# Gated delta-rule layer, then softmax attention and an eight-expert mixture

A Trainium2 kernel in raw Bass, and a series of changes to it. Each change is traced through the code, then its result is given.

Every engine runs its own queue and takes the batches in order: `gdn(i, ...)` builds the chunked delta-rule layer of batch i, and at named milestones `beside` slips in the FFN steps of the batch before, in the fixed order of `FFN_STEPS`. `pe` fills eight PSUM banks by the table of `bank_uses`, `act` and `dve` empty them, `pool` does powers, multiplies and block set-up, and `sp` moves `xin` in and `moe` out. `Gam` is a shared buffer: `X`, `Dg`, `Eb`, `XB`, `T1`, `R`, `W`, `O` and `yT` are views of parts of it used at different times. Order between engines comes only from counted semaphores; a `Signal` with `per` increments a batch turns count k of batch i into the threshold i * per + k.

## The inputs

The reference program's inputs, by name, type and shape:

~~~text
L0_attn_x: float32 [32, 256, 128]
L0_attn_Wq: float32 [128, 1024]
L0_attn_Wk: float32 [128, 1024]
L0_attn_Wv: float32 [128, 1024]
L0_attn_Wg: float32 [128, 1024]
L0_attn_Wo: float32 [1024, 128]
L0_attn_bw: float32 [128, 16]
L0_attn_bb: float32 [16]
L0_attn_gkw: float32 [128, 16]
L0_attn_gkb: float32 [16]
L0_attn_qcw: float32 [1024, 1, 4]
L0_attn_qcb: float32 [1024]
L0_attn_kcw: float32 [1024, 1, 4]
L0_attn_kcb: float32 [1024]
L0_attn_vcw: float32 [1024, 1, 4]
L0_attn_vcb: float32 [1024]
L0_attn_A_log: float32 [16]
L0_attn_D_param: float32 [16]
L0_attn_dt_bias: float32 [16]
L0_attn_onorm_w: float32 [64]
L0_ffn_ln1_g: float32 [128]
L0_ffn_ln1_b: float32 [128]
L0_ffn_ln2_g: float32 [128]
L0_ffn_ln2_b: float32 [128]
L0_ffn_Wq: float32 [128, 128]
L0_ffn_Wk: float32 [128, 128]
L0_ffn_Wv: float32 [128, 128]
L0_ffn_Wo: float32 [128, 128]
L0_ffn_Wg: float32 [128, 8]
L0_ffn_W1: float32 [8, 128, 512]
L0_ffn_b1: float32 [8, 512]
L0_ffn_W2: float32 [8, 512, 128]
L0_ffn_b2: float32 [8, 128]
~~~

## The kernel

This version passes the check below. Parts that the changes do not touch are left out, as marked.

~~~python
from contextlib import ExitStack
import numpy as np
import concourse.bass as bass
from concourse import mybir
F32 = mybir.dt.float32
BF16 = mybir.dt.bfloat16
ALU = mybir.AluOpType
ACT = mybir.ActivationFunctionType
AX = mybir.AxisListType
P = 128
T = 256
NT = T // P
HID = 128
H = 16
DH = 64
CH = H * DH
NC = CH // P
KT = 4
PAD = KT - 1
NU = NT * H
FH = 16
FD = HID // FH
NE = 8
FF = 512
NF = FF // P
SB = 32
GW = P + 1
EPS_NORM = 1e-6
EPS_LN = 1e-5
NCONV = 3 * NC // 2
NS = 3
ROW6 = 6 * FD
SPLIT_Q = (0, 0, 1, 0, 2, 1)
SPLIT_K = (0, 1, 0, 2, 0, 1)
class Signal:
    def __init__(self, sem, per):
        self.sem, self.per = sem, per
    def at(self, i, k):
        if isinstance(i, tuple):
            return i[0] * self.per + (k - i[1] * self.per)
        return i * self.per + k
def bank_uses():
# ... lines 43 to 48 left out
    for h in range(H):
        g += [(("alpha", h), h % 2, "v_Gam", h + 1), (("kk", h), 2 + h % 2, "v_NP", h + 1)]
    g += [(("kT", half), half, "v_Kt", 2 + half) for half in range(2)]
    g += [(("join1", half), 2 + half, "a_T1", half + 1) for half in range(2)]
    g += [(("join2", half), half, "a_Z", 2) for half in range(2)]
    for t in range(NT):
        for half in range(2):
            g += [(("top", t, half), half, "a_W", 4 * t + half + 1),
                  (("cross", t, half), 2 + half, "v_R", 4 * t + half + 1),
                  (("low", t, half), half, "a_W", 4 * t + half + 3)]
        if not t:
            g += [("S", 4, "a_S", 1)]
# ... lines 61 to 67 left out
    f += [(("max", h), 5 + h % 3, "v_mx", h + 1) for h in range(FH)]
    f += [(("mrow", c), 5 + c % 3, "v_mrow", 1 if c == 0 else NC // 2) for c in range(NC // 2)]
    f += [(("st", h), 5 + h % 2, "a_pT", h + 1) for h in range(FH)]
    f += [(("pv", half), 7, "a_ctx9", half + 1) for half in range(2)]
    f += [(("ctx", t), 5 + t, "v_ctx", 2 * t + 2) for t in range(NT)]
    f += [("ctxT", 7, "a_ctxT", 1), ("fWo", 5, "v_x2", 1), ("mT", 6, "a_hT", 2), ("router", 7, "v_lg", 2),
          ("wT", 5, "v_wT", 1), ("b2", 6, "v_moe", 1)]
    for e in range(NE):
# ... lines 76 to 78 left out
FFN_STEPS = ([(step, 0) for step in ("norm", "silu", "y")] + [("yT", t) for t in range(NT)]
             + [(step, 0) for step in ("Wo", "ln", "hT", "fqk", "fv")] + [("rep", c) for c in range(NC)]
             + [("max", h) for h in range(FH)] + [("mrow", m) for m in range(NC // 2)]
             + [("att", h) for h in range(FH + 1)]
             + [("ctx", t) for t in range(NT)] + [(step, 0) for step in ("ctxT", "fWo", "mT", "router", "wT", "b2")]
             + [("expert", e) for e in range(NE + 1)])
BESIDE = {("conv", 0): ("norm", 0), ("conv", 1): ("silu", 0), ("conv", 2): ("y", 0), ("conv", 3): ("yT", 1),
          ("conv", 4): ("Wo", 0), ("conv", 5): ("ln", 0), ("conv", 7): ("hT", 0), ("conv", 8): ("fqk", 0),
          ("conv", 9): ("fv", 0), ("conv", 11): ("rep", 0)}
BESIDE.update({("head", h): ("rep", h // 2) for h in range(2, H)})
BESIDE["kT"] = ("max", 3)
BESIDE.update({("block", r): ("max", 4 + r) for r in range(12)})
BESIDE.update({("block", 13): ("mrow", NC // 2 - 1)})
BESIDE["block", SB - 2] = ("ctxT", 0)
BESIDE.update({"join": ("fWo", 0), ("top", 0): ("mT", 0), ("cross", 0): ("router", 0), ("low", 0): ("wT", 0),
               "S": ("expert", 1), ("o", 0): ("expert", 3), ("top", 1): ("expert", 4), ("cross", 1): ("expert", 5),
               ("low", 1): ("expert", 6), ("o", 1): ("expert", 8)})
def beside(ffn, j):
    taken = [0]
    def upto(milestone):
        if milestone is None or milestone in BESIDE:
            end = len(FFN_STEPS) if milestone is None else FFN_STEPS.index(BESIDE[milestone]) + 1
            for step, n in FFN_STEPS[taken[0]:end]:
                ffn(j, step, n)
            taken[0] = max(taken[0], end)
    return upto
def alone(milestone):
    pass
OWN_SIGNAL = {"sums", ("pv", 0), ("pv", 1)}
def program(nc, a, out):
    B = a["x"].shape[0]
    table = bank_uses()
    signals = {}
    with ExitStack() as ctx:
        def sb(name, shape, dt=F32):
            return ctx.enter_context(nc.sbuf_tensor(name, shape, dt))
        def signal(name, per):
            signals[name] = Signal(ctx.enter_context(nc.semaphore(name)), per)
            return signals[name]
        def sem(name):
            return ctx.enter_context(nc.semaphore(name))
        banks = [ctx.enter_context(nc.psum_tensor(f"bank{b}", [P, 512], F32)) for b in range(8)]
# ... lines 121 to 132 left out
        def begun(i, k):
            return k > 0 or not (isinstance(i, int) and i == 0)
        def carry_waits(eng):
            eng.sem_inc(passed, 1)
        def bank(use):
            return banks[bank_of[use]]
        def full_at(i, use):
            return bank_full[bank_of[use]], Signal(None, full_per[bank_of[use]]).at(i, filled[use])
        def emptied(use):
            name, k = before[use]
            return signals[name], k + 10 ** 6 - signals[name].per if k < 0 else k
        def reused(i, use):
            return begun(i, emptied(use)[1])
        def free_at(i, use):
            sig, k = emptied(use)
            return sig.sem, sig.at(i, k)
        def full(use):
            return bank_full[bank_of[use]]
# ... lines 151 to 204 left out
        GT = sb("GT", [H, GW])
        Gc = sb("Gc", [P, 2, H])
        QK = sb("QK", [P, NC, 2, T])
# ... lines 208 to 213 left out
        V = sb("V", [P, NT, H, DH])
        Gam = sb("Gam", [P, H, NT * GW])
        NP = sb("NP", [P, NU, 2, P])
        tmpb = sb("tmpb", [P, SB * SB // 4])
        Z = sb("Z", [P, NU, 2 * SB])
        Kt = sb("Kt", [P, H, DH])
        S = sb("S", [P, NC, DH])
        ms = sb("ms", [P, NT, H])
        def over(tile, n, shape):
            letters = "abcd"[:len(tile.shape) - 1]
            flat = tile[:].rearrange(f"p {' '.join(letters)} -> p ({' '.join(letters)})")
            size = int(np.prod(shape))
            names = "uvw"[:len(shape)]
            return flat[:, 1024 * n:1024 * n + size].rearrange(
                f"p ({' '.join(names)}) -> p {' '.join(names)}", **dict(zip(names, shape)))
        Dg = over(Gam, 0, [SB, NU])
        Eb = over(Gam, 1, [SB, SB])
        X = over(Gam, 2, [SB, SB])
        XB = over(Gam, 3, [SB, NU])
        O = [over(Gam, 0, [H, DH]), over(Gam, 3, [H, DH])]
        yT = [over(Gam, 1, [NC, P]), over(Gam, 2, [NC, P])]
        T1 = over(Gam, 0, [NU, SB])
        R = over(Gam, 1, [H, DH])
        W = over(Gam, 2, [H, DH])
# ... lines 238 to 280 left out
        def v9_tile():
            return v9[:, 0:NT * FH * (FD + 1)].rearrange("p (t h d) -> p t h d", t=NT, h=FH)
# ... lines 283 to 311 left out
        p_blk = signal("p_blk", 4)
        v_blk = signal("v_blk", 1 + 2 * (SB - 1) + 5)
        a_T1 = signal("a_T1", 2)
        a_Z = signal("a_Z", 2)
        v_Kt = signal("v_Kt", 3)
        a_W = signal("a_W", 8)
        v_R = signal("v_R", 6)
# ... lines 319 to 355 left out
        def batches(eng, gdn, ffn):
            gdn(0, alone)
            if B > 1:
                gdn(1, beside(ffn, 0))
            if B > 2:
                with eng.Fori(2, B) as i:
                    gdn(i, beside(ffn, (i, 1)))
            beside(ffn, B - 1)(None)
        block = ctx.enter_context(nc.Block())
        stage = NP[:, :, :, :].rearrange("p u a b -> p (u a b)")
        n_q = NS * NC * P
# ... lines 367 to 382 left out
                 (fW[:, 0, :], a["fWq"]), (fW[:, 1, :], a["fWk"]), (fW[:, 2, :], a["fWv"]), (fW[:, 3, :], a["fWo"]),
                 (ln_gb[:, 0:1], a["ln1_g"]), (ln_gb[:, 1:2], a["ln1_b"]),
                 (ln_gb[:, 2:3], a["ln2_g"]), (ln_gb[:, 3:4], a["ln2_b"]),
                 (Wr[:], a["fWg"]), (W1[:], a["W1"].rearrange("e d f -> d e f")), (b1[:], a["b1"]),
                 (W2[:], a["W2"].rearrange("e (c p) d -> p e c d", p=P)), (b2[:], a["b2"])]
        def bc(ap, n):
            sh = list(ap.shape)
            return ap.unsqueeze(len(sh)).to_broadcast(sh + [n])
        def x_rows(i):
            return a["x"][bass.ds(i, 1)].rearrange("a (t p) d -> p (a t) d", p=P)
        def out_rows(i):
            return out[bass.ds(i, 1)].rearrange("a (t p) d -> p (a t) d", p=P)
        HALF = [slice(0, 8), slice(8, 16)]
        PARITY = [slice(0, H, 2), slice(1, H, 2)]
        ROWS = [slice(SB * q, SB * q + SB) for q in range(P // SB)]
        TOK = [slice(t * P, t * P + P) for t in range(NT)]
        def head_rows_of(h):
            return slice((h % 2) * DH, (h % 2) * DH + DH)
        def pair(tile):
            return tile[:].rearrange("p (a t) -> p a t", a=2)
        def by_head(tile):
            return tile[:].rearrange("p (h d) -> p h d", h=8)
        def by_unit(tile):
            return tile[:].rearrange("p (u s) -> p u s", u=16)
        @block.sync
        def _(sp):
            for dst, src in loads:
                sp.dma_start(dst, src).then_inc(loaded, 16)
            sp.dma_start(xin[:], x_rows(0)).then_inc(x_in.sem, 16)
            def load(i, following):
                sp.wait_ge(p_x1.sem, p_x1.at(i, 1))
                sp.dma_start(xin[:], x_rows(following)).then_inc(x_in.sem, 16)
            def store(i, which):
                sp.wait_ge(v_moe.sem, v_moe.at(i, v_moe.per))
                sp.dma_start(out_rows(which), moe[:]).then_inc(out_stored.sem, 16)
# ... lines 418 to 426 left out
            sp.wait_ge(out_stored.sem, out_stored.at(B, 0))
        @block.gpsimd
        def _(pool):
            g = nc.gpsimd
# ... lines 431 to 437 left out
            g.memset(GT[:], 1.0).then_inc(pool_consts, 1)
            pool.wait_ge(pool_consts, 8)
            pool.wait_ge(loaded, 16 * len(loads))
            def root(i, t):
                pool.wait_ge(v_ms.sem, v_ms.at(i, 3 * t + 3))
                g.tensor_tensor(fo[:, t, :], ms[:, t, :], neg_half[:, 0:1].to_broadcast([P, H]), ALU.pow)\
                    .then_inc(p_f.sem, 1)
            def normalise(j, t):
                pool.wait_ge(p_f.sem, p_f.at(j, t + 1))
                g.tensor_tensor(O[t], O[t], bc(fo[:, t, :], DH), ALU.mult).then_inc(p_on.sem, 1)
                pool.wait_ge(p_on.sem, p_on.at(j, 2 * t + 1))
                g.tensor_tensor(O[t], O[t], onorm[:].unsqueeze(1).to_broadcast([P, H, DH]), ALU.mult)\
                    .then_inc(p_on.sem, 1)
            def gdn(i, meanwhile):
                pool.wait_ge(v_ln.sem, v_ln.at(i, 3))
                g.tensor_tensor(rstd[:], mv[:, :, 1], neg_half[:, 0:1].to_broadcast([P, NT]),
                                ALU.pow).then_inc(p_rstd.sem, 1)
                for c in range(NC):
                    meanwhile(("conv", c))
                    b = c % 2
                    pool.wait_ge(a_silu.sem, a_silu.at(i, c + 1))
                    if begun(i, c - 1):
                        pool.wait_ge(sums_done.sem, sums_done.at(i, c - 1))
                    g.tensor_tensor(sq[:, b, 2, :], qs[:, b, 0, :], qs[:, b, 1, :], ALU.mult).then_inc(p_sq.sem, 1)
                    if begun(i, c - 1):
                        pool.wait_ge(v_QK.sem, v_QK.at(i, c - 1))
                    g.tensor_tensor(qc[:, b], qs[:, b], cos[:].unsqueeze(1).to_broadcast([P, 2, T]),
                                    ALU.mult).then_inc(p_rope.sem, 1)
                    pool.wait_ge(v_rot.sem, v_rot.at(i, c + 1))
                    g.tensor_tensor(rot[:, b], rot[:, b], sin[:].unsqueeze(1).to_broadcast([P, 2, T]),
                                    ALU.mult).then_inc(p_rope.sem, 1)
                meanwhile(("conv", NC))
                pool.wait_ge(v_sum.sem, v_sum.at(i, 2))
                g.tensor_tensor(nrm[:], sk[:, :, 1, :], half_c[:, 0:1].unsqueeze(1).to_broadcast([P, NT, H]),
                                ALU.pow).then_inc(p_nrm.sem, 1)
                pool.wait_ge(v_Kt.sem, v_Kt.at(i, 1))
                carry_waits(pool)
                g.memset(X, 0.0).then_inc(p_blk.sem, 1)
                pool.wait_ge(p_blk.sem, p_blk.at(i, 1))
                carry_waits(pool)
                g.memset(X.rearrange("p t c -> p (t c)")[:, ::SB + 1], 1.0).then_inc(p_blk.sem, 1)
                for q in (2, 3):
                    pool.wait_ge(p_blk.sem, p_blk.at(i, q))
                    carry_waits(pool)
                    g.tensor_copy(Dg[ROWS[q]], NP[ROWS[q], :, 1, ROWS[q]].rearrange("p u t -> p t u"))\
                        .then_inc(p_blk.sem, 1)
                meanwhile(("block", SB - 2))
                meanwhile("join")
                pool.wait_ge(p_blk.sem, p_blk.at(i, 4))
                pool.wait_ge(v_sum.sem, v_sum.at(i, 6))
                pool.wait_ge(a_T1.sem, a_T1.at(i, 2))
                g.tensor_tensor(Dv[:], V[:, 0], bc(dd[:, 0, :], DH), ALU.mult).then_inc(p_Dv.sem, 1)
                meanwhile("S")
                for half in range(2):
                    pool.wait_ge(v_R.sem, v_R.at(i, 3 + half))
                    g.tensor_tensor(R[:, PARITY[half], :], V[:, 1, PARITY[half], :], R[:, PARITY[half], :],
                                    ALU.subtract).then_inc(p_R1.sem, 1)
                pool.wait_ge(v_O.sem, v_O.at(i, 2))
                g.tensor_tensor(Dv[:], V[:, 1], bc(dd[:, 1, :], DH), ALU.mult).then_inc(p_Dv.sem, 1)
                pool.wait_ge(p_Dv.sem, p_Dv.at(i, 2))
                for half in range(2):
                    pool.wait_ge(v_QS.sem, v_QS.at(i, half + 1))
                    g.tensor_tensor(Dv[:, PARITY[half], :], Dv[:, PARITY[half], :], Kt[:, PARITY[half], :],
                                    ALU.add).then_inc(p_Dv.sem, 1)
                if begun(i, 0):
                    pool.wait_ge(v_moe.sem, v_moe.at((i, 1), 1))
                carry_waits(pool)
                g.tensor_copy(x1[:], xin[:]).then_inc(p_x1.sem, 1)
                for t in range(NT):
                    root(i, t)
                    if t == 0:
                        normalise(i, t)
                meanwhile(None)
            def ffn(j, step, n):
                if step == "norm":
                    normalise(j, 1)
                elif step in ("ln", "fWo"):
                    for k in (0, 1) if step == "ln" else (2,):
                        pool.wait_ge(f_ln.sem, f_ln.at(j, 5 * k + 3))
                        g.tensor_tensor(frstd[:], fmv[:, :, 1], neg_half[:, 0:1].to_broadcast([P, NT]),
                                        ALU.pow).then_inc(fp_rstd.sem, 1)
                elif step == "b2":
                    g.tensor_tensor(x1[:], x1[:], x2[:], ALU.add).then_inc(p_xs.sem, 1)
            batches(pool, gdn, ffn)
        @block.scalar
        def _(act):
            s = nc.scalar
# ... lines 525 to 533 left out
            def first_tap(i, n):
                use = ("qk", n) if n < NC else ("v", n - NC)
                which = ((0, n), (1, n)) if n < NC else ((2, 2 * (n - NC)), (2, 2 * (n - NC) + 1))
                act.wait_ge(*full_at(i, use))
                ps = pair(bank(use))
# ... lines 539 to 546 left out
            def silu(i, n):
                act.wait_ge(v_conv.sem, v_conv.at(i, 6 * (n + 1)))
                if n < NC:
                    if begun(i, 2 * n - 3):
                        act.wait_ge(p_rope.sem, p_rope.at(i, 2 * n - 3))
                    if begun(i, n - 1):
                        act.wait_ge(v_rot.sem, v_rot.at(i, n - 1))
                    s.activation(qs[:, n % 2], acc[:, n % 2], ACT.Silu).then_inc(a_silu.sem, 1)
                    act.wait_ge(a_silu.sem, a_silu.at(i, n + 1))
                    if begun(i, n - 1):
                        act.wait_ge(sums_done.sem, sums_done.at(i, n - 1))
                    s.activation(sq[:, n % 2, 0:2, :], qs[:, n % 2], ACT.Square).then_inc(a_sq.sem, 1)
                else:
                    m = n - NC
                    s.activation(vs[:, 2 * m:2 * m + 2, :], acc[:, n % 2], ACT.Silu).then_inc(a_silu.sem, 1)
            def square(i, t):
                act.wait_ge(v_O.sem, v_O.at(i, 2 * t + 2))
                s.activation(squares[t], O[t], ACT.Square).then_inc(a_osq.sem, 1)
            def gdn(i, meanwhile):
# ... lines 566 to 568 left out
                act.wait_ge(v_gate.sem, v_gate.at(i, 3))
                s.activation(eabs[:], nabs[:], ACT.Exp).then_inc(a_gate.sem, 1)
                s.activation(emin[:], zmin[:], ACT.Exp).then_inc(a_gate.sem, 1)
                for n in range(NCONV + 1):
                    if n < NCONV:
                        first_tap(i, n)
                    if n == 1:
                        act.wait_ge(v_gate.sem, v_gate.at(i, 20))
                        s.activation(alpha[:], lpp[:], ACT.Exp).then_inc(a_gate.sem, 1)
                    if n >= 1:
                        silu(i, n - 1)
                    meanwhile(("conv", n))
                meanwhile(("head", H - 1))
                act.wait_ge(v_Kt.sem, v_Kt.at(i, 1))
                for q in (0, 1):
                    s.copy(Dg[ROWS[q]], NP[ROWS[q], :, 1, ROWS[q]].rearrange("p u t -> p t u")).then_inc(a_diag.sem, 1)
                meanwhile(("block", SB - 2))
                for half in range(2):
                    act.wait_ge(*full_at(i, ("join1", half)))
                    ps = bank(("join1", half))
                    for q in (1, 3):
                        ins = s.copy(T1[ROWS[q], 16 * half:16 * half + 16, :], by_unit(ps)[ROWS[q]])
                    ins.then_inc(a_T1.sem, 1)
                for half in range(2):
                    act.wait_ge(*full_at(i, ("join2", half)))
                    ps = bank(("join2", half))
                    for q in (0, 2):
                        ins = s.mul(Z[ROWS[q], 16 * half:16 * half + 16, SB:2 * SB], by_unit(ps)[ROWS[q]], -1.0)
                    ins.then_inc(a_Z.sem, 1)
                meanwhile("join")
                for t in range(NT):
                    for what, rows in (("top", slice(0, DH)), ("low", slice(DH, P))):
                        for half in range(2):
                            act.wait_ge(*full_at(i, (what, t, half)))
                            ps = bank((what, t, half))
                            if t:
                                act.wait_ge(*full_at(i, ("o", 0, 1)))
                            s.copy(W[rows, HALF[half], :], by_head(ps)[rows]).then_inc(a_W.sem, 1)
                        if t and what == "low":
                            square(i, 0)
                        meanwhile((what, t))
                        if what == "top":
                            meanwhile(("cross", t))
                    if t == 0:
                        act.wait_ge(*full_at(i, "S"))
                        ps = bank("S")
                        s.copy(S[:], by_head(ps)).then_inc(a_S.sem, 1)
                        meanwhile("S")
                        meanwhile(("o", 0))
                meanwhile(("o", 1))
                square(i, 1)
                for t in range(NT):
                    for half in range(2):
                        act.wait_ge(*full_at(i, ("g", t, half)))
                        s.copy(V[:, t, HALF[half], :], by_head(bank(("g", t, half)))).then_inc(a_g.sem, 1)
                meanwhile(None)
            def context(j, half):
                act.wait_ge(pv_done.sem, pv_done.at(j, 2 * half + 2))
                s.copy(ctx9[:, 2 * half:2 * half + 2, :], pair(bank(("pv", half)))).then_inc(a_ctx9.sem, 1)
            def ffn(j, step, n):
                if step == "silu":
                    for t in range(NT):
# ... lines 631 to 655 left out
                elif step == "ctx" and n == 0:
                    context(j, 1)
                elif step == "ctxT":
                    act.wait_ge(*full_at(j, "ctxT"))
                    s.copy(ctxT[:], bank("ctxT")[:, 0:T]).then_inc(a_ctxT.sem, 1)
                elif step == "mT":
                    act.wait_ge(*full_at(j, "mT"))
# ... lines 663 to 678 left out
            batches(act, gdn, ffn)
        @block.tensor
        def _(pe):
            mm = nc.tensor.matmul
            def product(out_, lhsT, rhs, first=True, last=True):
                return mm(out_, lhsT, rhs, start=first, stop=last)
            def turn(out_, in_, n=P):
                return nc.tensor.transpose(out_, in_, ident[0:n, 0:n])
# ... lines 687 to 689 left out
            def sums(i, c):
                if c == 0 and reused(i, "sums"):
                    pe.wait_ge(*free_at(i, "sums"))
                ps = bank("sums")
                dst = ps[:, 0:NT * 3 * H].rearrange("p (t a h) -> p t a h", t=NT, a=3)
                pe.wait_ge(a_sq.sem, a_sq.at(i, c + 1))
                pe.wait_ge(p_sq.sem, p_sq.at(i, c + 1))
                for t in range(NT):
                    for kind in range(3):
                        ins = product(dst[:, t, kind, 2 * c:2 * c + 2], sq[:, c % 2, kind, TOK[t]], head_rows[:])
                ins.then_inc(sums_done.sem, 1)
            def gdn(i, meanwhile):
# ... lines 702 to 715 left out
                for n in range(NCONV + 2):
# ... lines 717 to 724 left out
                    if n == 6:
# ... lines 726 to 728 left out
                        ps = bank("GT")
                        carry_waits(pe)
                        turn(ps[:, 0:H], GT[:, 1:GW], H)
                        turn(ps[:, H:2 * H], GT[:, 0:P], H).then_inc(full("GT"), 1)
                    if n < NCONV:
                        use = ("qk", n) if n < NC else ("v", n - NC)
                        which = ((0, n), (1, n)) if n < NC else ((2, 2 * (n - NC)), (2, 2 * (n - NC) + 1))
                        if reused(i, use):
                            pe.wait_ge(*free_at(i, use))
# ... lines 738 to 753 left out
                for h in range(H):
# ... lines 755 to 768 left out
                    ins.then_inc(full(("kk", h)), 1)
                    meanwhile(("head", h))
                for half in range(2):
                    if reused(i, ("kT", half)):
# ... lines 773 to 777 left out
                meanwhile("kT")
                meanwhile(("block", SB - 2))
                pe.wait_ge(v_blk.sem, v_blk.at(i, v_blk.per))
                for half in range(2):
                    if reused(i, ("join1", half)):
                        pe.wait_ge(*free_at(i, ("join1", half)))
                    ps = bank(("join1", half))
                    carry_waits(pe)
                    for u in range(16):
                        for q in (0, 2):
                            ins = product(by_unit(ps)[ROWS[q + 1], u, :], NP[ROWS[q], 16 * half + u, 1, ROWS[q + 1]],
                                          XB[ROWS[q], :, 16 * half + u])
                    ins.then_inc(full(("join1", half)), 1)
                for half in range(2):
                    if reused(i, ("join2", half)):
                        pe.wait_ge(*free_at(i, ("join2", half)))
                    ps = bank(("join2", half))
                    pe.wait_ge(a_T1.sem, a_T1.at(i, half + 1))
                    carry_waits(pe)
                    for u in range(16):
                        for q in (0, 2):
                            ins = product(by_unit(ps)[ROWS[q], u, :], T1[ROWS[q + 1], 16 * half + u, :],
                                          Z[ROWS[q + 1], 16 * half + u, SB:2 * SB])
                    ins.then_inc(full(("join2", half)), 1)
                meanwhile("join")
                pe.wait_ge(v_V.sem, v_V.at(i, 4))
                top, low = slice(0, DH), slice(DH, P)
                for t in range(NT):
                    right = V[:, 0] if t == 0 else R[:]
                    for half in range(2):
                        if reused(i, ("top", t, half)):
                            pe.wait_ge(*free_at(i, ("top", t, half)))
                        ps = bank(("top", t, half))
                        if t:
                            pe.wait_ge(p_R1.sem, p_R1.at(i, 2))
                        carry_waits(pe)
                        for k in range(8):
                            h = 8 * half + k
                            ins = product(by_head(ps)[top, k, :], Z[top, t * H + h, :], right[top, h, :])
                        ins.then_inc(full(("top", t, half)), 1)
                    meanwhile(("top", t))
                    for half in range(2):
                        if reused(i, ("cross", t, half)):
                            pe.wait_ge(*free_at(i, ("cross", t, half)))
                        ps = bank(("cross", t, half))
                        pe.wait_ge(a_W.sem, a_W.at(i, 4 * t + half + 1))
                        carry_waits(pe)
                        for k in range(8):
                            h = 8 * half + k
                            ins = product(by_head(ps)[low, k, :], NP[top, t * H + h, 1, DH:P], W[top, h, :])
                        ins.then_inc(full(("cross", t, half)), 1)
                    meanwhile(("cross", t))
                    for half in range(2):
                        if reused(i, ("low", t, half)):
                            pe.wait_ge(*free_at(i, ("low", t, half)))
                        ps = bank(("low", t, half))
                        pe.wait_ge(v_R.sem, v_R.at(i, 4 * t + half + 1))
                        carry_waits(pe)
                        for k in range(8):
                            h = 8 * half + k
                            ins = product(by_head(ps)[low, k, :], Z[low, t * H + h, :], R[low, h, :])
                        ins.then_inc(full(("low", t, half)), 1)
                    meanwhile(("low", t))
                    if t == 0:
                        if reused(i, "S"):
                            pe.wait_ge(*free_at(i, "S"))
                        ps = bank("S")
                        pe.wait_ge(v_Kt.sem, v_Kt.at(i, 3))
                        pe.wait_ge(a_W.sem, a_W.at(i, 4))
                        for h in range(H):
                            ins = product(by_head(ps)[head_rows_of(h), h // 2, :], Kt[:, h, :], W[:, h, :])
                        ins.then_inc(full("S"), 1)
                        for what, kind in (("KS", 1), ("QS", 0)):
                            for half in range(2):
                                pe.wait_ge(a_S.sem, a_S.at(i, 1))
                                if reused(i, (what, half)):
                                    pe.wait_ge(*free_at(i, (what, half)))
                                ps = bank((what, half))
                                for k in range(8):
                                    h = 2 * k + half
                                    ins = product(by_head(ps)[:, k, :], QK[head_rows_of(h), h // 2, kind, TOK[1]],
                                                  S[head_rows_of(h), h // 2, :])
                                ins.then_inc(full((what, half)), 1)
                        meanwhile("S")
                    for half in range(2):
# ... lines 863 to 879 left out
            def ffn(j, step, n):
                use = (step, n) if step in ("rep", "max", "mrow", "ctx") else step
                if step in ("Wo", "hT", "fqk", "fv", "rep", "max", "mrow", "ctx", "ctxT", "fWo", "mT", "router",
                            "wT", "b2"):
                    if reused(j, use):
# ... lines 885 to 963 left out
                elif step == "ctxT":
                    pe.wait_ge(v_ctx.sem, v_ctx.at(j, 2 * NT))
                    for t in range(NT):
                        ins = turn(ps[:, TOK[t]], ctxn[:, t, :])
                    ins.then_inc(full("ctxT"), 1)
                elif step == "fWo":
                    pe.wait_ge(a_ctxT.sem, a_ctxT.at(j, 1))
# ... lines 971 to 1015 left out
        def _(dve):
# ... lines 1017 to 1022 left out
            def layer_norm(i, x_, st, mv_, rs, out_, sig, k, rsig, rk):
# ... lines 1024 to 1026 left out
                dve.wait_ge(sig.sem, sig.at(i, k + 1))
                carry_waits(dve)
                for t in range(NT):
                    ins = v.bn_aggr(mv_[:, t, :], st[:, t, :])
# ... lines 1031 to 1104 left out
            def mean_square(i, t):
                dve.wait_ge(a_osq.sem, a_osq.at(i, t + 1))
                v.tensor_reduce(ms[:, t, :], squares[t], AX.X, ALU.add).then_inc(v_ms.sem, 1)
                dve.wait_ge(v_ms.sem, v_ms.at(i, 3 * t + 1))
                v.scalar_tensor_tensor(ms[:, t, :], sk[:, t, 0, :], DH * EPS_NORM, ms[:, t, :], ALU.mult, ALU.add)\
                    .then_inc(v_ms.sem, 1)
                dve.wait_ge(v_ms.sem, v_ms.at(i, 3 * t + 2))
                v.tensor_scalar(ms[:, t, :], ms[:, t, :], 1.0 / DH, None, ALU.mult).then_inc(v_ms.sem, 1)
            def gdn(i, meanwhile):
# ... lines 1114 to 1124 left out
                for n in range(NCONV + 1):
# ... lines 1126 to 1137 left out
                    if 1 <= n <= NC:
                        c = n - 1
                        dve.wait_ge(a_silu.sem, a_silu.at(i, c + 1))
                        if begun(i, c - 1):
                            dve.wait_ge(v_QK.sem, v_QK.at(i, c - 1))
                        carry_waits(dve)
                        v.stream_shuffle(rot[:, c % 2], qs[:, c % 2], swap).then_inc(v_rot.sem, 1)
                    if 2 <= n <= NC + 1:
# ... lines 1146 to 1156 left out
                for h in range(H + 1):
# ... lines 1158 to 1162 left out
                    if h >= 1:
# ... lines 1164 to 1171 left out
                        ins.then_inc(v_NP.sem, 1)
                    meanwhile(("head", h))
                v.tensor_tensor(fac[:], es[:, 0, :], Gam[:, :, P], ALU.mult).then_inc(v_Kt.sem, 1)
                dve.wait_ge(v_Kt.sem, v_Kt.at(i, 1))
                for half in range(2):
                    dve.wait_ge(*full_at(i, ("kT", half)))
                    ps = bank(("kT", half))
                    v.tensor_tensor(Kt[:, HALF[half], :], by_head(ps), bc(fac[:, HALF[half]], DH), ALU.mult)\
                        .then_inc(v_Kt.sem, 1)
                meanwhile("kT")
                dve.wait_ge(a_diag.sem, a_diag.at(i, 2))
                dve.wait_ge(p_blk.sem, p_blk.at(i, 4))
                v.transpose(Eb[:], Dg[:]).then_inc(v_blk.sem, 1)
                for r in range(SB - 1):
                    n, w = SB - 1 - r, r + 1
                    dve.wait_ge(v_blk.sem, v_blk.at(i, 1 + 2 * r))
                    tmp_ = tmpb[:, 0:n * w].rearrange("p (a b) -> p a b", a=n)
                    v.tensor_tensor(tmp_, Eb[:, r + 1:, r:r + 1].to_broadcast([P, n, w]),
                                    X[:, r:r + 1, 0:w].to_broadcast([P, n, w]), ALU.mult).then_inc(v_blk.sem, 1)
                    dve.wait_ge(v_blk.sem, v_blk.at(i, 2 + 2 * r))
                    v.tensor_tensor(X[:, r + 1:, 0:w], X[:, r + 1:, 0:w], tmp_, ALU.subtract).then_inc(v_blk.sem, 1)
                    meanwhile(("block", r))
                dve.wait_ge(v_blk.sem, v_blk.at(i, 1 + 2 * (SB - 1)))
                v.transpose(XB[:], X[:].rearrange("p t c -> p c t")).then_inc(v_blk.sem, 1)
                for q in range(4):
                    off = SB * (q % 2)
                    v.transpose(Z[ROWS[q], :, off:off + SB].rearrange("p u t -> p t u"), X[ROWS[q]])\
                        .then_inc(v_blk.sem, 1)
                low = slice(DH, P)
                for t in range(NT):
                    meanwhile("join" if t == 0 else ("o", 0))
                    meanwhile(("top", t))
                    right = V[:, 0] if t == 0 else R[:]
                    for half in range(2):
                        dve.wait_ge(*full_at(i, ("cross", t, half)))
                        ps = bank(("cross", t, half))
                        if t:
                            dve.wait_ge(p_R1.sem, p_R1.at(i, 2))
                        v.tensor_tensor(R[low, HALF[half], :], right[low, HALF[half], :], by_head(ps)[low],
                                        ALU.subtract).then_inc(v_R.sem, 1)
                    if t:
                        mean_square(i, 0)
                    meanwhile(("cross", t))
                    meanwhile(("low", t))
                    if t == 0:
                        for half in range(2):
                            dve.wait_ge(*full_at(i, ("KS", half)))
                            ps = bank(("KS", half))
                            v.tensor_tensor(R[:, PARITY[half], :], by_head(ps), bc(Gc[:, 0, PARITY[half]], DH), ALU.mult)\
                                .then_inc(v_R.sem, 1)
                        for half in range(2):
                            dve.wait_ge(*full_at(i, ("QS", half)))
                            ps = bank(("QS", half))
                            v.tensor_tensor(Kt[:, PARITY[half], :], by_head(ps), bc(Gc[:, 1, PARITY[half]], DH), ALU.mult)\
                                .then_inc(v_QS.sem, 1)
                        meanwhile("S")
                    for half in range(2):
                        dve.wait_ge(*full_at(i, ("o", t, half)))
                        ps = bank(("o", t, half))
                        dve.wait_ge(p_Dv.sem, p_Dv.at(i, 1 if t == 0 else 4))
                        v.tensor_tensor(O[t][:, HALF[half], :], by_head(ps), Dv[:, HALF[half], :], ALU.add)\
                            .then_inc(v_O.sem, 1)
# ... lines 1234 to 1351 left out
def tables():
# ... lines 1353 to 1377 left out
    c["c_earlier"] = np.tile((np.arange(NE)[None, :] < np.arange(NE)[:, None]).reshape(1, -1), (P, 1))
    return {k: np.ascontiguousarray(x, dtype=np.float32) for k, x in c.items()}
def kernel(**inputs):
# ... lines 1381 to 1398 left out
    for k, v in arrays.items():
        v = np.ascontiguousarray(v)
        feed[f"in_{k}"] = v
        args[k] = nc.dram_tensor(f"in_{k}", v.shape, mybir.dt.from_np(v.dtype), kind="ExternalInput").ap()
    out = nc.dram_tensor("out", x["L0_attn_x"].shape, F32, kind="ExternalOutput").ap()
# ... lines 1404 to 1407 left out
~~~

## The check

Each version is built for the chip and then run in the instruction-level simulator with its race detector on. The run must end, and the outputs must be finite and agree with the reference within bounds. A version can fail by a data race (a PSUM bank conflict among them), a semaphore race, a deadlock, NaN or inf, wrong values, a read of memory that it has not written, or a refusal by the build. The simulator fills memory that was never written with NaN and refuses most reads of bytes that still belong to an earlier tile.

## Change 1, to the kernel above

~~~diff
--- before.py
+++ after.py
@@ -392,6 +392,7 @@
             return a["x"][bass.ds(i, 1)].rearrange("a (t p) d -> p (a t) d", p=P)
         def out_rows(i):
             return out[bass.ds(i, 1)].rearrange("a (t p) d -> p (a t) d", p=P)
+        QUARTERS = (4, 8, 12, 16)
         HALF = [slice(0, 8), slice(8, 16)]
         PARITY = [slice(0, H, 2), slice(1, H, 2)]
         ROWS = [slice(SB * q, SB * q + SB) for q in range(P // SB)]
@@ -470,7 +471,7 @@
                 pool.wait_ge(v_sum.sem, v_sum.at(i, 2))
                 g.tensor_tensor(nrm[:], sk[:, :, 1, :], half_c[:, 0:1].unsqueeze(1).to_broadcast([P, NT, H]),
                                 ALU.pow).then_inc(p_nrm.sem, 1)
-                pool.wait_ge(v_Kt.sem, v_Kt.at(i, 1))
+                pool.wait_ge(v_Kt.sem, v_Kt.at(i, 3))
                 carry_waits(pool)
                 g.memset(X, 0.0).then_inc(p_blk.sem, 1)
                 pool.wait_ge(p_blk.sem, p_blk.at(i, 1))
~~~

The change adds an unused tuple `QUARTERS` and makes `pool` wait for the third count of `v_Kt` rather than the first before it clears `X`. Two things are to be checked: whether `dve` can reach that third count without any `p_blk` increment that `pool` issues after the wait, and whether the wait orders the memset of `X` after every access to the part of `Gam` beneath it.

`v_Kt` has `per` 3. In a batch `dve` raises it once for `fac` and once for each `Kt` half, so the new threshold is 3i + 3. For the halves `dve` awaits its own first count and the fills of `("kT", 0)` and `("kT", 1)`. These reuse banks 0 and 1 after `("alpha", 14)` and `("alpha", 15)`, emptied by `v_Gam` counts 15 and 16. `dve.wait_ge(p_blk.sem, p_blk.at(i, 4))` stands below the halves. The FFN steps "norm" and "ln" of `pool` ran by `("conv", NC)`, and its next is "fWo". No printed line up to the third count needs anything from behind the wait.

`X` is floats 2048 to 3071 of `Gam`, whose heads are 258 floats wide. `fac` reads column 128 of every head; for heads 8 to 11 that is 2192, 2450, 2708 and 2966, beneath `X`. `dve` waits for that read's count before either half, so count 3 contains count 1. The halves read PSUM and `fac` and write `Kt`. The memset keeps every order that the first count gave it.

Verdict: it passes the check.

Result: the version passed the check.

## Change 2, to the kernel above

~~~diff
--- before.py
+++ after.py
@@ -501,7 +501,6 @@
                                     ALU.add).then_inc(p_Dv.sem, 1)
                 if begun(i, 0):
                     pool.wait_ge(v_moe.sem, v_moe.at((i, 1), 1))
-                carry_waits(pool)
                 g.tensor_copy(x1[:], xin[:]).then_inc(p_x1.sem, 1)
                 for t in range(NT):
                     root(i, t)
~~~

The change removes the `carry_waits(pool)` call, an increment of `passed`, that stands just before `pool` copies `xin` to `x1`. Two things are to be checked: whether the copy stays ordered after the `v_moe` wait and the earlier accesses of `x1` without that increment, and whether the copy's read of `xin` is ordered after the load counted by `x_in` through waits `pool` has already made.

For batch i the threshold `v_moe.at((i, 1), 1)` is (i - 1) * per + 1, the first `v_moe` count of the batch before; only batch 0 skips it. The wait stands on the `pool` queue directly before `g.tensor_copy(x1[:], xin[:])`, just as the wait in `root` stands directly before its power. The removed call raises `passed`, a count shared by `pool`, `pe` and `dve` that no printed line awaits, and itself waits for nothing. The "b2" add into `x1` ran on this queue at `meanwhile("S")`. The first `v_moe` count of a batch is raised by `dve` in its "b2" step, behind its wait for `p_xs`, the increment on that add, so the copy follows that add through the `v_moe` wait.

Batch i's rows enter through `xin`. `pool` opens the batch at `v_ln.at(i, 3)`, the count of the layer norm whose `mv` it turns into `rstd`, and the removed call is no wait, so the copy stands after the load counted by `x_in` as it did in the kernel above. `sp` starts the following load only past `p_x1.at(i, 1)`, an increment attached to the copy itself. Both waits are untouched.

Verdict: it passes the check.

Result: the version passed the check.

## Change 3, to the kernel above

~~~diff
--- before.py
+++ after.py
@@ -482,7 +482,6 @@
                     g.tensor_copy(Dg[ROWS[q]], NP[ROWS[q], :, 1, ROWS[q]].rearrange("p u t -> p t u"))\
                         .then_inc(p_blk.sem, 1)
                 meanwhile(("block", SB - 2))
-                meanwhile("join")
                 pool.wait_ge(p_blk.sem, p_blk.at(i, 4))
                 pool.wait_ge(v_sum.sem, v_sum.at(i, 6))
                 pool.wait_ge(a_T1.sem, a_T1.at(i, 2))
~~~

The change removes the "join" milestone from `pool`, so its "fWo" step runs at the "S" milestone, after the first multiply into `Dv`. Two things are to be checked: whether `a_T1` reaches its second count without needing the `fp_rstd` increment that "fWo" supplies, and whether the later "fWo" step still reads the intended `fmv` and precedes the "b2" add into `x1`.

`a_T1` counts the two halves of the `T1` copies on `act`, each behind a fill of `("join1", half)`. `pe` issues both fills above its own `meanwhile("join")`, after waiting for all 68 counts of `v_blk`, and `dve` issues those above its "join" milestone. `pool` gives `fp_rstd` twice at "ln" and a third time at "fWo", and the steps through `("ctxT", 0)` all precede "fWo". Between its "join" milestone and its wait for `p_Dv`, the `gdn` of `dve` raises `v_R` and `v_QS`; its `v_sum` counts are earlier. So the multiply into `Dv` can finish while `dve` is still in its "fWo" step. It no longer follows the `f_ln` wait of "fWo", but its own three waits stay, and the second `a_T1` count lies behind every `v_blk` count, so it still follows all that `dve` did before those counts.

At "S" the slice `FFN_STEPS[taken[0]:end]` resumes at "fWo", with "b2" four places later. The step waits for `f_ln` count 5 * 2 + 3 = 13, so `fmv` holds the third norm and the first two norms' ten counts are complete. `dve` leaves this batch only past `p_Dv` count 4, raised by `pool` after "S", so `fmv` is not overwritten early. The "b2" add keeps its place.

Verdict: it passes the check.

Result: the version passed the check.
